# A change to a kernel

A Trainium2 kernel in Tile for eight cores. Each change is traced through the code before it is run; then its result is given, and at the end why.

## The inputs

From the reference program:

~~~python
kernel_name = 'mk_adj_resnorm_d1_adj_r2_7db58c'
_drawn_inputs = setup_float32
def setup_float32(seed: int=0):
    np.random.seed(seed)
    _w = jnp.asarray
    def _rec_inputs():
        import jax
        import jax.numpy as jnp
        _gk = jax.random.key(0)
        x = -0.0004039 + 1 * jax.random.normal(jax.random.fold_in(_gk, 1), (64, 128, 384), jnp.float32)
        _w = (1.0 + jnp.arange(128, dtype=jnp.float32)) ** (-0.5)
        _w = _w / _w.mean()
        _pij = jnp.clip(0.015625 * _w[:, None] * _w[None, :], 0.0, 1.0)
        _a = jax.random.uniform(jax.random.fold_in(_gk, 2), (64, 128, 128)) < _pij
        _af = _a.astype(jnp.float32)
        adj = _af
        return (x, adj)
    x, adj = _rec_inputs()
    def _L0_gnn_setup():
        import jax, jax.numpy as jnp
        import numpy as np
        B, S, H, L = (32, 256, 384, 2)
        def _layer_norm(z, a, b, eps=0.001):
            mu = jnp.mean(z, axis=-1, keepdims=True)
            sigma = jnp.std(z, axis=-1, keepdims=True, ddof=1)
            return (z - mu) / (sigma + eps) * a + b
        key = jax.random.key(0)
        ks = jax.random.split(key, 6)
        hidden_state = jax.random.normal(ks[0], (B, S, H), dtype=jnp.float32)
        adjacency_matrix = (jax.random.uniform(ks[1], (B, S, S)) < 0.2).astype(jnp.float32)
        W_left = 0.05 * jax.random.normal(ks[2], (L, H, H), dtype=jnp.float32)
        W_right = 0.05 * jax.random.normal(ks[3], (L, H, H), dtype=jnp.float32)
        W_lin = 0.05 * jax.random.normal(ks[4], (L, H, H), dtype=jnp.float32)
        b_lin = jnp.zeros((L, H), dtype=jnp.float32)
        ln_a = jnp.ones((L, H), dtype=jnp.float32)
        ln_b = jnp.zeros((L, H), dtype=jnp.float32)
        return {'hidden_state': hidden_state, 'adjacency_matrix': adjacency_matrix, 'W_left': W_left, 'W_right': W_right, 'W_lin': W_lin, 'b_lin': b_lin, 'ln_a': ln_a, 'ln_b': ln_b}
    _L0_gnn_all = _L0_gnn_setup()
    _L0_gnn_in = {k: v for k, v in _L0_gnn_all.items() if k in ('W_left', 'W_right', 'W_lin', 'b_lin', 'ln_a', 'ln_b')}
    del _L0_gnn_all
    return {'x': x, 'adj': adj, 'L0_gnn_W_left': _L0_gnn_in['W_left'], 'L0_gnn_W_right': _L0_gnn_in['W_right'], 'L0_gnn_W_lin': _L0_gnn_in['W_lin'], 'L0_gnn_b_lin': _L0_gnn_in['b_lin'], 'L0_gnn_ln_a': _L0_gnn_in['ln_a'], 'L0_gnn_ln_b': _L0_gnn_in['ln_b']}
def setup_float32(seed=0):
    import zlib
    import numpy as np
    out = dict(_drawn_inputs(seed))
    spreads = {'L0_gnn_b_lin': (0.0, 0.1), 'L0_gnn_ln_a': (1.0, 0.2), 'L0_gnn_ln_b': (0.0, 0.1)}
    factors = {}
    for name, (base, spread) in spreads.items():
        noise = np.random.default_rng([zlib.crc32(name.encode()), seed]).standard_normal(out[name].shape)
        drawn = base * np.exp(spread * noise) if base else spread * noise
        out[name] = jnp.asarray(drawn.astype(out[name].dtype))
    for name, factor in factors.items():
        out[name] = (out[name] * factor).astype(out[name].dtype)
    return out
def setup_inputs():
    return {k: jnp.asarray(v).astype(jnp.bfloat16) for k, v in setup_float32(0).items()}
~~~

## The kernel

This version passes the check below.

~~~python
import math
import concourse.bass as bass
from concourse import mybir
from concourse.libnrt import PhysicalAddress, get_dma_mask_from_physical, logical_to_physical_core_id
F32 = mybir.dt.float32
BF = mybir.dt.bfloat16
ALU = mybir.AluOpType
ACT = mybir.ActivationFunctionType
ENG = mybir.EngineType
H = 384
KC = 3
G = 8
NP = 4
TEMPER = math.sqrt(float(H))
def input_shard_spec():
    ax = ("core_a", "core_b", "hbm")
    return {"x": (ax, None, None), "adj": (ax, None, None)}
def kernel(tc, ins, outs):
    nc = tc.nc
    x, adj, out = ins["x"], ins["adj"], outs[0]
    w_left, w_right, w_lin = ins["L0_gnn_W_left"], ins["L0_gnn_W_right"], ins["L0_gnn_W_lin"]
    b_lin, ln_a, ln_b = ins["L0_gnn_b_lin"], ins["L0_gnn_ln_a"], ins["L0_gnn_ln_b"]
    from contextlib import ExitStack
    with ExitStack() as es:
        const = es.enter_context(tc.tile_pool(name="const", bufs=1))
        work = es.enter_context(tc.tile_pool(name="work", bufs=2))
        psp = es.enter_context(tc.tile_pool(name="psp", bufs=2, space=bass.MemoryType.PSUM))
        psh = es.enter_context(tc.tile_pool(name="psh", bufs=2, space=bass.MemoryType.PSUM))
        psu = es.enter_context(tc.tile_pool(name="psu", bufs=1, space=bass.MemoryType.PSUM))
        psc = es.enter_context(tc.tile_pool(name="psc", bufs=2, space=bass.MemoryType.PSUM))
        pst = es.enter_context(tc.tile_pool(name="pst", bufs=1, space=bass.MemoryType.PSUM))
        wz = const.tile([128, 256], BF, name="wz")
        ident = const.tile([128, 128], BF, name="ident")
        tri = const.tile([128, 128], F32, name="tri")
        ones = const.tile([128, 1], BF, name="ones")
        row1 = const.tile([1, 128], BF, name="row1")
        cm = const.tile([128, 2, 2], F32, name="cm")
        half = const.tile([128, 2, 2], F32, name="half")
        nc.vector.memset(wz[:], 0.0)
        nc.vector.memset(ones[:], 1.0)
        nc.vector.memset(row1[:], 1.0)
        nc.vector.memset(half[:, 0], 0.5)
        nc.vector.memset(half[:, 1], -0.5)
        nc.vector.memset(cm[:, :, 0], -1.0 / (H * math.sqrt(H)))
        nc.vector.memset(cm[:, :, 1], 1.0 / H)
        nc.gpsimd.memset(ident[:], 1.0)
        nc.gpsimd.affine_select(out=ident[:], in_=ident[:], pattern=[[-1, 128]], compare_op=ALU.is_equal,
                                fill=0.0, base=0, channel_multiplier=1)
        nc.gpsimd.memset(tri[:], 1.0)
        nc.gpsimd.affine_select(out=tri[:], in_=tri[:], pattern=[[1, 128]], compare_op=ALU.is_gt,
                                fill=0.0, base=0, channel_multiplier=-1)
        xs = [const.tile([128, 2, H], BF, name=f"x{q}") for q in range(NP)]
        adjs = [const.tile([128, 2, 128], BF, name=f"adj{q}") for q in range(NP)]
        wl = [const.tile([128, KC, H], BF, name=f"wl{l}") for l in range(2)]
        wr = [const.tile([128, KC, H], BF, name=f"wr{l}") for l in range(2)]
        wn = [const.tile([128, KC, H], BF, name=f"wn{l}") for l in range(2)]
        wt = [const.tile([128, KC, H], BF, name=f"wt{l}") for l in range(2)]
        def ld_x(q):
            nc.sync.dma_start(out=xs[q][:], in_=x[2 * q:2 * q + 2].rearrange("g p h -> p g h"))
        def ld_adj(q):
            (nc.scalar if q == 0 else nc.sync).dma_start(out=adjs[q][:], in_=adj[2 * q:2 * q + 2].rearrange("g p h -> p g h"))
        def ld_w(eng, t, w, l):
            eng.dma_start(out=t[l][:], in_=w[l].rearrange("(c p) h -> p c h", p=128))
        ld_x(0)
        ld_w(nc.scalar, wl, w_left, 0)
        ld_w(nc.sync, wr, w_right, 0)
        ld_adj(0)
        ld_w(nc.sync, wn, w_lin, 0)
        ld_x(1)
        bb = const.tile([128, 2, H], BF, name="bb")
        ab1 = const.tile([128, 2, H], BF, name="ab1")
        ab0b = const.tile([128, 2, KC], BF, name="ab0b")
        ab0 = const.tile([128, 2, KC], F32, name="ab0")
        nc.gpsimd.dma_start(out=bb[:], in_=b_lin[:, :].unsqueeze(0).broadcast_to([128, 2, H]))
        ld_adj(1)
        ld_x(2)
        nc.gpsimd.dma_start(out=ab0b[:, 0, :], in_=ln_a[0].rearrange("(c p) -> p c", p=128))
        nc.gpsimd.dma_start(out=ab0b[:, 1, :], in_=ln_b[0].rearrange("(c p) -> p c", p=128))
        ld_adj(2)
        ld_w(nc.sync, wl, w_left, 1)
        ld_w(nc.sync, wr, w_right, 1)
        ld_w(nc.sync, wn, w_lin, 1)
        ld_x(3)
        ld_adj(3)
        nc.gpsimd.dma_start(out=ab1[:, 0, :], in_=ln_a[1:2].broadcast_to([128, H]))
        nc.gpsimd.dma_start(out=ab1[:, 1, :], in_=ln_b[1:2].broadcast_to([128, H]))
        bsum = const.tile([128, 2], F32, name="bsum")
        bbc = const.tile([128, 2, H], BF, name="bbc")
        junk = const.tile([128, H], BF, name="junk")
        def bias(l):
            nc.scalar.activation(out=junk[:], in_=bb[:, l, :], func=ACT.Copy, scale=1.0 / H,
                                 accum_out=bsum[:, l:l + 1])
            nc.vector.tensor_scalar(out=bbc[:, l, :], in0=bb[:, l, :], scalar1=bsum[:, l:l + 1], scalar2=None,
                                    op0=ALU.subtract)
        hT = [[const.tile([128, KC, 256], BF, name=f"hT{l}_{q}") for q in range(NP)] for l in range(2)]
        hl = [[const.tile([128, 2, 386], BF, name=f"hl{l}_{q}") for q in range(NP)] for l in range(2)]
        for l in range(2):
            for q in range(NP):
                nc.gpsimd.memset(hl[l][q][:, :, H:H + 1], 1.0)
        adjT = [const.tile([128, 2, 128], BF, name=f"adjT{q}") for q in range(NP)]
        msel = [const.tile([128, 2, 128], BF, name=f"msel{q}") for q in range(NP)]
        ot = [const.tile([128, H], BF, name=f"o{g}") for g in range(G)]
        stage = [const.tile([128, 7, H], BF, name=f"stage{g}") for g in range(G)]
        def xpose(q, first=False):
            if first:
                for k, (pool, tag) in enumerate([(pst, "pt"), (psu, "u"), (psc, "pc")]):
                    pt = pool.tile([128, 256], BF, name="pt0", tag=tag)
                    for g in range(2):
                        nc.tensor.transpose(pt[:, g * 128:(g + 1) * 128], xs[q][:, g, k * 128:(k + 1) * 128], ident[:])
                    (nc.scalar.copy if k == 1 else nc.vector.tensor_copy)(hT[0][q][:, k], pt[:])
                return
            pt = pst.tile([128, KC, 256], BF, name="pt", tag="pt")
            for k in range(KC):
                for g in range(2):
                    nc.tensor.transpose(pt[:, k, g * 128:(g + 1) * 128], xs[q][:, g, k * 128:(k + 1) * 128], ident[:])
            nc.vector.tensor_copy(hT[0][q][:], pt[:])
        def apose(q, pool, tag):
            pt = pool.tile([128, 2, 128], BF, name="pta", tag=tag)
            for g in range(2):
                nc.tensor.transpose(pt[:, g, :], adjs[q][:, g, :], ident[:])
            nc.vector.tensor_copy(adjT[q][:], pt[:])
            up = work.tile([128, 2, 128], BF, name="up")
            lo = work.tile([128, 2, 128], BF, name="lo")
            nc.gpsimd.affine_select(out=up[:], in_=adjs[q][:], pattern=[[0, 2], [1, 128]], compare_op=ALU.is_gt,
                                    fill=0.0, base=0, channel_multiplier=-1)
            nc.gpsimd.affine_select(out=lo[:], in_=adjT[q][:], pattern=[[0, 2], [-1, 128]], compare_op=ALU.is_ge,
                                    fill=0.0, base=0, channel_multiplier=1)
            nc.gpsimd.tensor_tensor(out=msel[q][:], in0=up[:], in1=lo[:], op=ALU.add)
        wms = {}
        def wmean(l, pool, tag):
            wm = const.tile([128, KC], F32, name=f"wm{l}")
            wms[l] = wm
            pm = pool.tile([128, KC], F32, name="pm", tag=tag)
            for c in range(KC):
                for k in range(KC):
                    nc.tensor.matmul(pm[:, c:c + 1], lhsT=wn[l][:, k, c * 128:(c + 1) * 128], rhs=ones[:],
                                     start=(k == 0), stop=(k == KC - 1))
            nc.scalar.activation(out=wm[:], in_=pm[:], func=ACT.Copy, scale=-1.0 / H)
        def wtr(l, c, pool, tag, act):
            wm = wms[l]
            pt = pool.tile([128, H], BF, name="ptw", tag=tag)
            for k in range(KC):
                nc.tensor.transpose(pt[:, k * 128:(k + 1) * 128], wn[l][:, k, c * 128:(c + 1) * 128], ident[:])
            if act:
                nc.scalar.activation(out=wt[l][:, c, :], in_=pt[:], func=ACT.Identity, bias=wm[:, c:c + 1])
            else:
                nc.vector.tensor_scalar(out=wt[l][:, c, :], in0=pt[:], scalar1=wm[:, c:c + 1], scalar2=None,
                                        op0=ALU.add)
        class Unit:
            def __init__(u, l, gs):
                u.l, u.gs, u.n, u.q, u.o = l, gs, len(gs), gs[0] // 2, gs[0] % 2
                u.cols = slice(u.o * 128, (u.o + u.n) * 128)
                u.gsl = slice(u.o, u.o + u.n)
        def stP(u, first=False, hook0=None, hook=None):
            l, q, n = u.l, u.q, u.n
            u.pT = work.tile([128, KC, n, 2, 128], BF, name=f"pT{n}")
            pps = {}
            order = [(c, si) for c in range(KC) for si in range(2)]
            if first:
                order = [(0, 0), (1, 0), (0, 1), (1, 1), (2, 0), (2, 1)]
            for c, si in order:
                w = (wl, wr)[si]
                if n == 2:
                    if si == 0:
                        if first and c == 2:
                            pps[c] = psc.tile([128, 2, 256], F32, name="pp2", tag="pc")
                        else:
                            pps[c] = psp.tile([128, 2, 256], F32, name="pp")
                    dst = pps[c][:, si, :]
                else:
                    if si == 0 and c != 1:
                        pps[c] = psp.tile([128, 2, 2, 128], F32, name="pp1", tag="pp")
                    dst = pps[c // 2 * 2][:, c % 2, si, :]
                for k in range(KC):
                    nc.tensor.matmul(dst, lhsT=w[l][:, k, c * 128:(c + 1) * 128], rhs=hT[l][q][:, k, u.cols],
                                     start=(k == 0), stop=(k == KC - 1))
                if si == 0:
                    continue
                if n == 2:
                    src = pps[c][:].rearrange("p s (g i) -> p s g i", g=2)
                    d = u.pT[:, c].rearrange("p g s i -> p s g i")
                    if c == 1 and l == 0:
                        nc.vector.tensor_copy(d, src)
                    else:
                        nc.scalar.copy(d, src)
                elif c == 1:
                    nc.scalar.copy(u.pT[:, 0:2, 0], pps[0][:])
                elif c == 2:
                    nc.scalar.copy(u.pT[:, 2, 0], pps[2][:, 0])
                if c == 0 and hook0 is not None:
                    hook0()
                if c == 1 and hook is not None:
                    hook()
        def stH(u, i, act=False):
            l, q, g = u.l, u.q, u.gs[i] % 2
            if i == 0:
                u.ph = {}
            ph = u.ph[i] = psh.tile([128, H], F32, name="ph")
            for k in range(KC):
                nc.tensor.matmul(ph[:], lhsT=hT[l][q][:, k, g * 128:(g + 1) * 128], rhs=wt[l][:, k, :],
                                 start=(k == 0), stop=(k == KC - 1 and not act))
            if act:
                nc.tensor.matmul(ph[:], lhsT=row1[:], rhs=bbc[0:1, l, :], start=False, stop=True)
        def evH(u, i, act=False):
            dst = hl[u.l][u.q][:, u.gs[i] % 2, 0:H]
            if act:
                nc.scalar.copy(dst, u.ph[i][:])
            else:
                nc.vector.tensor_tensor(out=dst, in0=u.ph[i][:], in1=bbc[:, u.l, :], op=ALU.add)
        def stU(u):
            n = u.n
            u.pu = psu.tile([128, n, 2, 128], F32, name=f"pu{n}", tag="u")
            for i, g in enumerate(u.gs):
                g = g % 2
                for k in range(KC):
                    nc.tensor.matmul(u.pu[:, i], lhsT=hT[u.l][u.q][:, k, g * 128:(g + 1) * 128], rhs=u.pT[:, k, i],
                                     start=(k == 0), stop=(k == KC - 1))
        def evU(u):
            n = u.n
            u.ut = work.tile([128, n, 128], F32, name=f"ut{n}")
            nc.vector.copy_predicated(out=u.pu[:, :, 0, :],
                                      mask=tri[:].bitcast(mybir.dt.uint32).unsqueeze(1).broadcast_to([128, n, 128]),
                                      data=u.pu[:, :, 1, :])
            nc.vector.tensor_tensor(out=u.ut[:], in0=u.pu[:, :, 0, :], in1=msel[u.q][:, u.gsl], op=ALU.mult)
        def evX(u):
            u.ex = work.tile([128, u.n, 128], BF, name=f"ex{u.n}")
            nc.scalar.activation(out=u.ex[:], in_=u.ut[:], func=ACT.Exp, scale=1.0 / TEMPER)
        def evE(u):
            u.eT = work.tile([128, u.n, 128], BF, name=f"eT{u.n}")
            nc.vector.tensor_tensor(out=u.eT[:], in0=u.ex[:], in1=adjT[u.q][:, u.gsl], op=ALU.mult)
        def small(name, n, *shape):
            return work.tile([128, n, *shape], F32, name=f"{name}{n}", bufs=4)
        def stC(u):
            n = u.n
            u.sm, u.sg, u.sd, u.rr = (small(x, n) for x in ("sm", "sg", "sd", "rr"))
            u.pcs = []
            for i, g in enumerate(u.gs):
                pc = psc.tile([128, H + 1], F32, name="pc", tag="pc")
                u.pcs.append(pc)
                nc.tensor.matmul(pc[:], lhsT=u.eT[:, i, :], rhs=hl[u.l][u.q][:, g % 2, 0:H + 1], start=True, stop=True)
                jk = work.tile([128, H], BF, name="jk")
                nc.scalar.activation(out=jk[:], in_=pc[:, 0:H], func=ACT.Square, scale=1.0 / math.sqrt(H - 1.0),
                                     accum_out=u.sm[:, i:i + 1])
            nc.gpsimd.tensor_tensor(out=u.sg[:], in0=u.sm[:], in1=half[:, 0, 0:n], op=ALU.pow)
        def rec(u):
            for i in range(u.n):
                nc.vector.tensor_scalar(out=u.sd[:, i:i + 1], in0=u.pcs[i][:, H:H + 1], scalar1=1e-3, scalar2=1e-13,
                                        op0=ALU.mult, op1=ALU.add)
            nc.vector.tensor_tensor(out=u.sd[:], in0=u.sd[:], in1=u.sg[:], op=ALU.add)
            nc.vector.reciprocal(u.rr[:], u.sd[:])
        def zz(u, g):
            z = work.tile([128, H], BF, name=f"z{g}")
            if g == 0:
                u.zs = [z]
                nc.vector.tensor_scalar(out=z[:], in0=u.pcs[g][:, 0:H], scalar1=u.rr[:, g:g + 1], scalar2=None,
                                        op0=ALU.mult)
            else:
                u.zs.append(z)
                nc.scalar.activation(out=z[:], in_=u.pcs[g][:, 0:H], func=ACT.Copy, scale=u.rr[:, g:g + 1])
        def stT(u):
            u.pt = pst.tile([128, KC, 256], BF, name="ptz", tag="pt")
            for k in range(KC):
                for g in range(2):
                    nc.tensor.transpose(u.pt[:, k, g * 128:(g + 1) * 128], u.zs[g][:, k * 128:(k + 1) * 128], ident[:])
        def relu(u):
            for k in range(KC):
                nc.scalar.activation(out=hT[1][u.q][:, k, :], in_=u.pt[:, k, :], func=ACT.Relu,
                                     scale=ab0[:, 0, k:k + 1], bias=ab0[:, 1, k:k + 1])
        def t1_(u, i):
            if i == 0:
                u.t, u.t2, u.y = ([work.tile([128, H], BF, name=f"{x}_{j}") for j in range(u.n)]
                                  for x in ("t1", "t2", "y"))
                u.st, u.vs, u.rs = (small(x, u.n) for x in ("st", "vs", "rs"))
                u.mn = small("mn", u.n, 2)
            nc.vector.scalar_tensor_tensor(out=u.t[i][:], in0=u.pcs[i][:, 0:H], scalar=u.rr[:, i:i + 1],
                                           in1=ab1[:, 0, :], op0=ALU.mult, op1=ALU.mult)
        def t2_(u, i, eng):
            eng.tensor_tensor(out=u.t2[i][:], in0=u.t[i][:], in1=ab1[:, 1, :], op=ALU.add)
        def y_(u):
            for i, g in enumerate(u.gs):
                nc.vector.scalar_tensor_tensor(out=u.y[i][:], in0=u.t2[i][:], scalar=0.0, in1=xs[u.q][:, g % 2, :],
                                               op0=ALU.max, op1=ALU.add, accum_out=u.st[:, i:i + 1])
            nc.vector.tensor_tensor(out=u.mn[:], in0=u.st[:].unsqueeze(2).broadcast_to([128, u.n, 2]),
                                    in1=cm[:, 0:u.n], op=ALU.mult)
        def sq2(u):
            for i in range(u.n):
                jk = work.tile([128, H], BF, name="jk2")
                nc.scalar.activation(out=jk[:], in_=u.y[i][:], func=ACT.Square, scale=1.0 / math.sqrt(H),
                                     bias=u.mn[:, i, 0:1], accum_out=u.vs[:, i:i + 1])
        def rs_(u):
            nc.gpsimd.tensor_scalar(out=u.vs[:], in0=u.vs[:], scalar1=1e-5, scalar2=None, op0=ALU.add)
            nc.gpsimd.tensor_tensor(out=u.rs[:], in0=u.vs[:], in1=half[:, 1, 0:u.n], op=ALU.pow)
        def out_(u):
            for i, g in enumerate(u.gs):
                nc.vector.tensor_scalar(out=ot[g][:], in0=u.y[i][:], scalar1=u.mn[:, i, 1:2], scalar2=u.rs[:, i:i + 1],
                                        op0=ALU.subtract, op1=ALU.mult)
        def send(cc, gi):
            for arm in tc.SwitchCoreId([ENG.Pool, ENG.SP], n=128):
                r = arm.logical % 8
                root = arm.logical - r
                ps, pd = (logical_to_physical_core_id(c, arm.node_id_4, trn_type="TRN2") for c in (arm.logical, root))
                if r == 0:
                    tot = 0
                    if gi == 0:
                        cc.wait_entry_barrier(synchronizes=[])
                    for s in range(1, 8):
                        src = logical_to_physical_core_id(root + s, arm.node_id_4, trn_type="TRN2")
                        tot += get_dma_mask_from_physical(src, ps).bit_count()
                    nc.sync.dma_start(out=out[gi], in_=ot[gi][:])
                    cc.wait_inc(cc.sems[gi], tot, acquire=[stage[gi][:]])
                    nc.sync.dma_start(out=out[8 + gi::8].rearrange("r p h -> p r h"), in_=stage[gi][:])
                else:
                    pa = PhysicalAddress.from_phys(pd, node_id=arm.node_id_4)
                    cc.remote_dma(stage[gi][:, r - 1, :], ot[gi][:], remote_sem=cc.sems[gi], pid=pa.pnc,
                                  routing_id=pa.rid, dma_engine_mask=get_dma_mask_from_physical(ps, pd))
        units = [Unit(l, [2 * q, 2 * q + 1]) for l, q in [(0, 0), (0, 1), (0, 2), (1, 0), (0, 3), (1, 1)]]
        units += [Unit(1, [g]) for g in range(4, 8)]
        with tc.collective(replica_groups=[list(range(8))], shared_outs=[s[:] for s in stage],
                           sems=G) as cc, tc.manual_schedule(
                               engines={ENG.PE, ENG.Activation, ENG.DVE, ENG.Pool, ENG.SP}):
            pw = psh.tile([128, 256], F32, name="pw", tag="ph")
            for _ in range(14):
                nc.tensor.matmul(pw[:], lhsT=wz[:, 0:128], rhs=wz[:], start=True, stop=True)
            u0 = units[0]
            xpose(0, first=True)
            stP(u0, first=True)
            apose(0, psc, "pc")
            xpose(1)
            wmean(0, psh, "ph")
            stU(u0)
            evU(u0)
            apose(1, pst, "pt")
            wtr(0, 0, psh, "ph", True)
            wtr(0, 1, psc, "pc", False)
            wtr(0, 2, psc, "pc", True)
            evX(u0)
            bias(0)
            evE(u0)
            pv = pv2 = None
            for n, cu in enumerate(units):
                l = cu.l
                nx = units[n + 1] if n + 1 < len(units) else None
                hook0 = hook = None
                if pv is not None and pv.l == 0:
                    def hook0():
                        zz(pv, 1)
                if n == 0:
                    def hook():
                        wmean(1, psu, "u")
                        xpose(2)
                elif n == 1:
                    def hook():
                        apose(2, pst, "pt")
                        wtr(1, 2, psu, "u", True)
                elif n == 2:
                    def hook():
                        xpose(3)
                elif n == 3:
                    def hook():
                        apose(3, pst, "pt")
                if nx is not None:
                    stP(nx, hook0=hook0, hook=hook)
                if n == 0:
                    for g in range(2):
                        stH(u0, g)
                        evH(u0, g)
                    wtr(1, 0, pst, "pt", True)
                if pv is not None and pv.l == 1:
                    y_(pv)
                if pv is not None and pv.l == 0:
                    stT(pv)
                stC(cu)
                single = nx is not None and nx.n == 1
                if pv2 is not None and pv2.n == 1:
                    out_(pv2)
                if single:
                    stH(nx, 0, act=True)
                    evH(nx, 0, act=True)
                if pv is not None:
                    if pv.l == 0:
                        relu(pv)
                    else:
                        sq2(pv)
                        rs_(pv)
                elif n == 0:
                    bias(1)
                    nc.vector.tensor_copy(ab0[:], ab0b[:])
                if nx is not None:
                    if not single:
                        stH(nx, 0)
                        evH(nx, 0)
                        if n == 0:
                            wtr(1, 1, pst, "pt", True)
                    stU(nx)
                    evU(nx)
                    evX(nx)
                    if not single:
                        stH(nx, 1)
                rec(cu)
                if l == 0:
                    zz(cu, 0)
                    if nx is not None:
                        evE(nx)
                        evH(nx, 1)
                else:
                    if cu.n == 2:
                        t1_(cu, 0)
                    if nx is not None:
                        evE(nx)
                    t1_(cu, cu.n - 1)
                    if nx is not None and not single:
                        evH(nx, 1)
                    for i in range(cu.n):
                        t2_(cu, i, nc.gpsimd if cu.n == 2 else nc.vector)
                if pv is not None and pv.l == 1 and pv.n == 2:
                    out_(pv)
                    for g in pv.gs:
                        send(cc, g)
                if pv2 is not None and pv2.n == 1:
                    send(cc, pv2.gs[0])
                pv2, pv = pv, cu
            y_(pv)
            sq2(pv)
            out_(pv2)
            send(cc, pv2.gs[0])
            rs_(pv)
            out_(pv)
            send(cc, pv.gs[0])
~~~

## The check

Each version is built for the chip and then run in the instruction-level simulator with its race detector on. The run must end, and the outputs must be finite and agree with the reference within bounds. A version can fail by a data race, a semaphore race, a deadlock, NaN or inf, wrong values, a read of memory that it has not written, or a refusal by the build. The simulator fills memory that was never written with NaN and refuses most reads of bytes that still belong to an earlier tile. Tile gives a tile its slot at its first write; tiles of one tag take their slots in the order in which the code first writes them, while other ready work may be reordered; a deadlock over slots is found when the kernel is built.

## Change 1, to the kernel above

~~~diff
--- before.py
+++ after.py
@@ -215,12 +215,13 @@
                 for k in range(KC):
                     nc.tensor.matmul(u.pu[:, i], lhsT=hT[u.l][u.q][:, k, g * 128:(g + 1) * 128], rhs=u.pT[:, k, i],
                                      start=(k == 0), stop=(k == KC - 1))
-        def evU(u):
+        def evS(u):
             n = u.n
             u.ut = work.tile([128, n, 128], F32, name=f"ut{n}")
             nc.vector.copy_predicated(out=u.pu[:, :, 0, :],
                                       mask=tri[:].bitcast(mybir.dt.uint32).unsqueeze(1).broadcast_to([128, n, 128]),
                                       data=u.pu[:, :, 1, :])
+        def evU(u):
             nc.vector.tensor_tensor(out=u.ut[:], in0=u.pu[:, :, 0, :], in1=msel[u.q][:, u.gsl], op=ALU.mult)
         def evX(u):
             u.ex = work.tile([128, u.n, 128], BF, name=f"ex{u.n}")
@@ -242,11 +243,13 @@
                 nc.scalar.activation(out=jk[:], in_=pc[:, 0:H], func=ACT.Square, scale=1.0 / math.sqrt(H - 1.0),
                                      accum_out=u.sm[:, i:i + 1])
             nc.gpsimd.tensor_tensor(out=u.sg[:], in0=u.sm[:], in1=half[:, 0, 0:n], op=ALU.pow)
-        def rec(u):
+        def rec_a(u):
             for i in range(u.n):
                 nc.vector.tensor_scalar(out=u.sd[:, i:i + 1], in0=u.pcs[i][:, H:H + 1], scalar1=1e-3, scalar2=1e-13,
                                         op0=ALU.mult, op1=ALU.add)
+        def rec_b(u):
             nc.vector.tensor_tensor(out=u.sd[:], in0=u.sd[:], in1=u.sg[:], op=ALU.add)
+        def rec_c(u):
             nc.vector.reciprocal(u.rr[:], u.sd[:])
         def zz(u, g):
             z = work.tile([128, H], BF, name=f"z{g}")
@@ -268,7 +271,7 @@
                                      scale=ab0[:, 0, k:k + 1], bias=ab0[:, 1, k:k + 1])
         def t1_(u, i):
             if i == 0:
-                u.t, u.t2, u.y = ([work.tile([128, H], BF, name=f"{x}_{j}") for j in range(u.n)]
+                u.t, u.t2, u.y = ([work.tile([128, H], BF, name=f"{x}_{j}", bufs=4) for j in range(u.n)]
                                   for x in ("t1", "t2", "y"))
                 u.st, u.vs, u.rs = (small(x, u.n) for x in ("st", "vs", "rs"))
                 u.mn = small("mn", u.n, 2)
@@ -280,6 +283,7 @@
             for i, g in enumerate(u.gs):
                 nc.vector.scalar_tensor_tensor(out=u.y[i][:], in0=u.t2[i][:], scalar=0.0, in1=xs[u.q][:, g % 2, :],
                                                op0=ALU.max, op1=ALU.add, accum_out=u.st[:, i:i + 1])
+        def mn_(u):
             nc.vector.tensor_tensor(out=u.mn[:], in0=u.st[:].unsqueeze(2).broadcast_to([128, u.n, 2]),
                                     in1=cm[:, 0:u.n], op=ALU.mult)
         def sq2(u):
@@ -313,7 +317,7 @@
                     pa = PhysicalAddress.from_phys(pd, node_id=arm.node_id_4)
                     cc.remote_dma(stage[gi][:, r - 1, :], ot[gi][:], remote_sem=cc.sems[gi], pid=pa.pnc,
                                   routing_id=pa.rid, dma_engine_mask=get_dma_mask_from_physical(ps, pd))
-        units = [Unit(l, [2 * q, 2 * q + 1]) for l, q in [(0, 0), (0, 1), (0, 2), (1, 0), (0, 3), (1, 1)]]
+        units = [Unit(l, [2 * q, 2 * q + 1]) for l, q in [(0, 0), (0, 1), (0, 2), (1, 0), (1, 1), (0, 3)]]
         units += [Unit(1, [g]) for g in range(4, 8)]
         with tc.collective(replica_groups=[list(range(8))], shared_outs=[s[:] for s in stage],
                            sems=G) as cc, tc.manual_schedule(
@@ -328,6 +332,7 @@
             xpose(1)
             wmean(0, psh, "ph")
             stU(u0)
+            evS(u0)
             evU(u0)
             apose(1, pst, "pt")
             wtr(0, 0, psh, "ph", True)
@@ -340,22 +345,23 @@
             for n, cu in enumerate(units):
                 l = cu.l
                 nx = units[n + 1] if n + 1 < len(units) else None
+                single = nx is not None and nx.n == 1
                 hook0 = hook = None
                 if pv is not None and pv.l == 0:
                     def hook0():
                         zz(pv, 1)
                 if n == 0:
                     def hook():
-                        wmean(1, psu, "u")
                         xpose(2)
                 elif n == 1:
                     def hook():
                         apose(2, pst, "pt")
-                        wtr(1, 2, psu, "u", True)
+                        wmean(1, psu, "u")
                 elif n == 2:
                     def hook():
+                        wtr(1, 2, psu, "u", True)
                         xpose(3)
-                elif n == 3:
+                elif n == 4:
                     def hook():
                         apose(3, pst, "pt")
                 if nx is not None:
@@ -364,65 +370,91 @@
                     for g in range(2):
                         stH(u0, g)
                         evH(u0, g)
-                    wtr(1, 0, pst, "pt", True)
-                if pv is not None and pv.l == 1:
+                    stU(nx)
+                if pv is not None and pv.l == 1 and not (single and pv.n == 1):
                     y_(pv)
+                    mn_(pv)
                 if pv is not None and pv.l == 0:
                     stT(pv)
+                if pv is not None and pv.l == 0 and single:
+                    relu(pv)
+                late = pv2 is not None and pv2.l == 1 and pv2.n == 1 and nx is not None
+                if late:
+                    sq2(pv2)
                 stC(cu)
-                single = nx is not None and nx.n == 1
-                if pv2 is not None and pv2.n == 1:
-                    out_(pv2)
+                if late:
+                    rs_(pv2)
                 if single:
                     stH(nx, 0, act=True)
                     evH(nx, 0, act=True)
-                if pv is not None:
-                    if pv.l == 0:
+                elif nx is not None:
+                    stH(nx, 0)
+                    evH(nx, 0)
+                if pv is not None and nx is not None:
+                    if pv.l == 0 and not single:
                         relu(pv)
-                    else:
+                    elif pv.l == 1 and pv.n == 2:
                         sq2(pv)
                         rs_(pv)
-                elif n == 0:
+                if nx is not None:
+                    if n != 0:
+                        stU(nx)
+                    evS(nx)
+                    rec_a(cu)
+                    evU(nx)
+                    evX(nx)
+                    rec_b(cu)
+                    if not single:
+                        stH(nx, 1)
+                        evH(nx, 1)
+                    elif pv is not None and pv.l == 1 and pv.n == 1:
+                        y_(pv)
+                    rec_c(cu)
+                    if l == 0:
+                        zz(cu, 0)
+                        evE(nx)
+                    else:
+                        if cu.n == 2:
+                            t1_(cu, 0)
+                        evE(nx)
+                        t1_(cu, cu.n - 1)
+                        for i in range(cu.n):
+                            t2_(cu, i, nc.gpsimd)
+                    if single and pv is not None and pv.l == 1 and pv.n == 1:
+                        mn_(pv)
+                    if pv is not None and pv.l == 1 and pv.n == 2:
+                        out_(pv)
+                        for g in pv.gs:
+                            send(cc, g)
+                    if late:
+                        out_(pv2)
+                        for g in pv2.gs:
+                            send(cc, g)
+                if n == 1:
+                    wtr(1, 0, pst, "pt", True)
+                    wtr(1, 1, psu, "u", False)
                     bias(1)
                     nc.vector.tensor_copy(ab0[:], ab0b[:])
                 if nx is not None:
-                    if not single:
-                        stH(nx, 0)
-                        evH(nx, 0)
-                        if n == 0:
-                            wtr(1, 1, pst, "pt", True)
-                    stU(nx)
-                    evU(nx)
-                    evX(nx)
-                    if not single:
-                        stH(nx, 1)
-                rec(cu)
-                if l == 0:
-                    zz(cu, 0)
-                    if nx is not None:
-                        evE(nx)
-                        evH(nx, 1)
-                else:
-                    if cu.n == 2:
-                        t1_(cu, 0)
-                    if nx is not None:
-                        evE(nx)
-                    t1_(cu, cu.n - 1)
-                    if nx is not None and not single:
-                        evH(nx, 1)
-                    for i in range(cu.n):
-                        t2_(cu, i, nc.gpsimd if cu.n == 2 else nc.vector)
-                if pv is not None and pv.l == 1 and pv.n == 2:
-                    out_(pv)
-                    for g in pv.gs:
-                        send(cc, g)
-                if pv2 is not None and pv2.n == 1:
-                    send(cc, pv2.gs[0])
-                pv2, pv = pv, cu
+                    pv2, pv = pv, cu
             y_(pv)
-            sq2(pv)
+            mn_(pv)
+            rec_a(cu)
+            rec_b(cu)
+            rec_c(cu)
+            t1_(cu, 0)
+            t2_(cu, 0, nc.vector)
+            y_(cu)
+            sq2(pv2)
+            rs_(pv2)
             out_(pv2)
             send(cc, pv2.gs[0])
+            mn_(cu)
+            sq2(pv)
             rs_(pv)
             out_(pv)
             send(cc, pv.gs[0])
+            sq2(cu)
+            rs_(cu)
+            out_(cu)
+            send(cc, cu.gs[0])
~~~

### Trace

1. Hunks in the diff's order.
   - `evU` splits into `evS` (allocates `ut`, predicated copy in `pu`, tag `u`) and `evU` (multiply by `msel`).
   - `rec` splits into `rec_a`, `rec_b` and `rec_c` on `sd`, `sg`, `rr`.
   - The tiles `t1`, `t2`, `y` get `bufs=4`.
   - `mn_` leaves `y_`.
   - Units 4 and 5 swap: (1,1) now precedes (0,3).
   - The prologue calls `evS(u0)` then `evU(u0)`.
   - `single` is computed earlier.
   - `wmean(1)` moves to the n=1 hook (tag `u`), `wtr(1,2)` to the n=2 hook, and `apose(3)` to n=4.
   - The loop body is reordered: `stU(nx)` is early at n=0, `late` handling is new, and `wtr(1,0)`, `wtr(1,1)`, `bias(1)` and the `ab0` copy move into `if n == 1:`.
   - The tail finishes the last three singles.

2. The split helpers. Does every caller of the old `evU` and `rec` still perform all parts? The prologue has both `evS(u0)` and `evU(u0)`. The loop runs `evS(nx)`, `rec_a(cu)`, `evU(nx)`, `evX(nx)`, `rec_b(cu)`, `rec_c(cu)` under `if nx is not None`. At n=9 there is no `nx`, and the tail supplies `rec_a(cu)`, `rec_b(cu)`, `rec_c(cu)`. `ut` is allocated in `evS` and first written in `evU`, so the pairing holds.

3. The unit order is now 0:(0,0), 1:(0,1), 2:(0,2), 3:(1,0), 4:(1,1), 5:(0,3), then 6 to 9 for graphs 4 to 7. Does each `stP(nx)` find its `hT`? Unit 2 at n=1 uses `hT[0][2]`, from `xpose(2)` in the n=0 hook. Unit 5 at n=4 uses `hT[0][3]`, from `xpose(3)` at n=2. `apose(3)` runs inside that same `stP` at n=4, ahead of `evU(nx)`, so `msel[3]` is traced before its reader. Unit 4 at n=3 reads `hT[1][1]`, from `relu` of unit 1 at n=2. Unit 6 at n=5 reads `hT[1][2]`, from `relu` of unit 2 at n=3. Unit 8 at n=7 reads `hT[1][3]`, from the early `relu(pv)` at n=6, where `pv` is unit 5 and `single` holds. The order of producers is sound here.

4. The layer 1 weights. `wms[1]` is made at n=1 in `stP`'s hook. `wtr(1, 0, pst, "pt", True)` and `wtr(1, 1, psu, "u", False)` follow at the end of n=1, and `wtr(1,2)` runs in the n=2 hook. The first reader of `wt[1]` is `stH(nx, 0)` for unit 3 at n=2, after the hook. `bbc[:, 1]` comes from `bias(1)` at n=1 and is first read by `evH` of unit 3 at n=2. These moved writers all precede their readers.

5. `ab0` moved with `bias(1)`, so its readers need the same walk. Who reads it? Only `relu`: `scale=ab0[:, 0, k:k + 1], bias=ab0[:, 1, k:k + 1]`. Who writes it? Only `nc.vector.tensor_copy(ab0[:], ab0b[:])`. The DMAs write `ab0b`, a different tile.
   - n=0: `pv` is None, so no `relu` runs. Previously the copy ran here, in `elif n == 0`. Now n=0 does not reach it. The end of the pass executes `pv2, pv = pv, cu`, leaving `pv` = unit 0.
   - n=1: `pv` is unit 0 with `l` = 0, `nx` is unit 2, and `single` is False because `nx.n` is 2. `hook0` runs `zz(pv, 1)`, `stT(pv)` makes `u.pt`, and then `if pv.l == 0 and not single:` calls `relu(pv)`. Its three activations read `ab0`.
   - Later in the same pass, after the `if nx is not None` block, `if n == 1:` reaches the copy that first writes `ab0`.

   So three reads of `ab0` are traced before any write of it.

6. Could scheduling move the copy ahead? Dependencies come from the access history in traced order, so a later write of the tile is ordered after the earlier reads rather than supplying them. The kernel also uses `manual_schedule` over Activation and DVE. Nothing else fills the bytes: `ab0` is its own `const` tile with `bufs=1`. The read has no written source and the slot itself is only given at the first write. This suspicion stays open as a failure.

7. PSUM tag `u` has one buffer. In code order its users are `pt0`, `pu` of unit 0, `pu` of unit 1 (early at n=0), `pm` of `wmean(1)` in the n=1 hook, `pu` of unit 2, `ptw` of `wtr(1,1)`, `ptw` of `wtr(1,2)`, and `pu` of units 3 to 9. Each predecessor's readers are traced earlier: unit 1's `evU` runs at n=0 before `pm`, and unit 2's runs at n=1 before `ptw`. No cycle of slots appears. Tag `pt` at n=1 goes `pta`, `ptz`, then `ptw`; `relu(pv)` releases `ptz` before the `wtr(1,0)` write.

8. Tag `pc` has two slots. At n=1 `stC` takes both, after `zz(u0,0)` at n=0 and `zz(u0,1)` in `hook0` have read unit 0's. In the layer 1 part `t1_` reads them in the same pass. For the last pass, `stC` of unit 9 takes one slot while unit 8's `t1_` is already traced at n=8.

9. The tail. At n=9 `single` is False, so `y_(pv)` and `mn_(pv)` run for unit 8, and the tail runs them again. The inputs `t2` and `xs` are unchanged, so the repeat writes the same values. Unit 7's `y_` and `mn_` were done at n=8, before `sq2(pv2)` in the tail. Unit 6 is finished by `late` at n=8. `send` is called for graphs 0 to 3, 4, 5, 6 and 7, once each.

10. Operand legality: `t2_` on `nc.gpsimd` takes `t`, `ab1` and `t2`, all in SBUF, so the Trainium skill's bar on GpSimd touching PSUM is not engaged. `bufs=4` adds two slots of 768 bytes for each of six names, 9216 bytes per partition. The growth is modest against roughly 208 KiB; the whole total is not formed here.

11. Weighing. The one fault found is certain on every schedule: at n=1 `relu` reads `ab0` before its only writer is issued. NaN or a wrong layer 1 would be its consequences, but the read of unwritten bytes is met first. The forecast is a read of memory that was never written.

Verdict before the run: it reads memory that it has not written, or goes out of bounds (chance of passing: 3 in 100).

### Result

The version read memory that it had not written, or went out of bounds.

~~~text
concourse.bass_interp.WorkerFailure: Worker process crashed during simulation: 1 (exit code 1), 2 (exit code 1), 3 (exit code 1), 4 (exit code 1), 5 (exit code 1), 6 (exit code 1), 7 (exit code 1), 8 (exit code 1)
Worker 1 raised RuntimeError: Attempt to read data for sbuf tensor ab0_158 (id: 32) accessed memory that's uninitialized
(The other workers' errors are in this exception's `raised`, and on stderr.)
~~~

## Trying a fix

Step 5 found this fault: worker 1's uninitialized `ab0_158` is the `ab0` read by `relu(pv)` at n=1. The change moved its copy to the end of that pass. The copy must precede this first `relu`; the n=0 block supplies it, leaving `bias(1)` moved.

~~~diff
--- before.py
+++ after.py
@@ -372,4 +372,5 @@
                         evH(u0, g)
                     stU(nx)
+                    nc.vector.tensor_copy(ab0[:], ab0b[:])
                 if pv is not None and pv.l == 1 and not (single and pv.n == 1):
                     y_(pv)
@@ -435,5 +436,4 @@
                     wtr(1, 1, psu, "u", False)
                     bias(1)
-                    nc.vector.tensor_copy(ab0[:], ab0b[:])
                 if nx is not None:
                     pv2, pv = pv, cu
~~~

The copy is traced at n=0, before every `relu`, and after the two DMAs that fill `ab0b`, so all six columns are written. It adds no tile and no PSUM slot, and waits only on those earlier DMAs. The remaining risk is a second fault hidden by the first stop, in the reordered tail or the `late` passes. Their tiles `y`, `mn` and `vs` are written before use, and each graph is sent once, so passing is likely. Chance of passing: 90 in 100.

The patched version passed the check.

The pass confirms that the copy at n=0 reaches all later `relu` calls, and that the rest of change 1 holds in the simulator; the patched version was not run on a chip. It cures the fault and gives up only the copy's move to n=1. "waits only on those earlier DMAs" leaves out the DVE work traced before the copy. Just before `relu(pv)` at n=1 would also serve.

## Why change 1 failed

The rule comes from the code and the stated check: for a tile that the core itself writes, such as `ab0`, the writer must precede its first reader in traced order. In the kernel before the change, the copy in `elif n == 0` provided that, one pass before the first `relu`.

A chip would be harmed too: the code leaves whatever bytes the slot holds as scale and bias for unit 0, so graphs 0 and 1 enter layer 1 wrong (not run).

The trace in hindsight. The forecast was right, and step 5 decided it by walking n=0 and n=1 by hand. Step 6 rests partly on how `manual_schedule` orders work, which is not printed; the message settles that the copy did not move ahead of the reads. The patched version keeps the `u`, `pt` and `pc` order, the repeated `y_(pv)` and the `bufs=4` growth, so its pass settles those doubts of steps 7 to 10 for the simulator. The six names at two added slots of 768 bytes recount to 9216.

To carry over. When a one-time setup copy is moved between passes of a software-pipelined loop, run the first passes by hand and find the first pass in which any stage reads that tile; here it was the previous unit's. The copy must come before that read, not merely in the same pass.
